# A change to a kernel

A Trainium2 kernel in Tile for eight cores. Each change is traced through the code before it is run; then its result is given, and at the end why.

## The inputs

From the reference program:

~~~python
kernel_name = 'mk_seq_preln_d1_jaxref_r8_61f6dc'
_drawn_inputs = setup_float32
def setup_float32(seed: int=0):
    np.random.seed(seed)
    _w = jnp.asarray
    def _L0_attn_setup():
        import jax, jax.numpy as jnp
        import numpy as np
        N_HEADS = 16
        HEAD_DIM = 64
        ROPE_THETA = 10000.0
        EPS = 1e-06
        def _rmsnorm(x, w):
            rms = jnp.sqrt(jnp.mean(jnp.square(x), axis=-1, keepdims=True) + EPS)
            return x / rms * w
        def _rope(x, cos, sin):
            x1, x2 = jnp.split(x, 2, axis=-1)
            return jnp.concatenate([x1 * cos - x2 * sin, x1 * sin + x2 * cos], axis=-1)
        key = jax.random.key(0)
        ks = jax.random.split(key, 3)
        B, T, C = (2, 256, 128)
        x = jax.random.normal(ks[0], (B, T, C), dtype=jnp.float32)
        wqkv = jax.random.normal(ks[1], (3 * N_HEADS * HEAD_DIM, C), dtype=jnp.float32) * C ** (-0.5)
        wo = jax.random.normal(ks[2], (C, N_HEADS * HEAD_DIM), dtype=jnp.float32) * (N_HEADS * HEAD_DIM) ** (-0.5)
        q_norm_w = jnp.ones((HEAD_DIM,), dtype=jnp.float32)
        k_norm_w = jnp.ones((HEAD_DIM,), dtype=jnp.float32)
        return {'x': x, 'wqkv': wqkv, 'wo': wo, 'q_norm_w': q_norm_w, 'k_norm_w': k_norm_w}
    _L0_attn_in = _L0_attn_setup()
    def _L0_ffn_setup():
        import math
        import jax, jax.numpy as jnp
        import numpy as np
        NUM_EXPERTS = 16
        TOP_K = 2
        CAPACITY_FACTOR = 1.25
        key = jax.random.key(0)
        k1, k2, k3, k4 = jax.random.split(key, 4)
        d, dff, E = (128, 512, NUM_EXPERTS)
        x = jax.random.normal(k1, (4, 256, d), dtype=jnp.float32)
        router_w = jax.random.normal(k2, (E, d), dtype=jnp.float32) * d ** (-0.5)
        router_b = jnp.zeros((E,), dtype=jnp.float32)
        w1 = jax.random.normal(k3, (E, d, dff), dtype=jnp.float32) * 0.02
        b1 = jnp.zeros((E, dff), dtype=jnp.float32)
        w2 = jax.random.normal(k4, (E, dff, d), dtype=jnp.float32) * 0.02
        b2 = jnp.zeros((E, d), dtype=jnp.float32)
        return {'x': x, 'router_w': router_w, 'router_b': router_b, 'w1': w1, 'b1': b1, 'w2': w2, 'b2': b2}
    _L0_ffn_in = _L0_ffn_setup()
    _d = {'L0_attn_x': _L0_attn_in['x'], 'L0_attn_wqkv': _L0_attn_in['wqkv'], 'L0_attn_wo': _L0_attn_in['wo'], 'L0_attn_q_norm_w': _L0_attn_in['q_norm_w'], 'L0_attn_k_norm_w': _L0_attn_in['k_norm_w'], 'L0_ffn_router_w': _L0_ffn_in['router_w'], 'L0_ffn_router_b': _L0_ffn_in['router_b'], 'L0_ffn_w1': _L0_ffn_in['w1'], 'L0_ffn_b1': _L0_ffn_in['b1'], 'L0_ffn_w2': _L0_ffn_in['w2'], 'L0_ffn_b2': _L0_ffn_in['b2']}
    _x0 = _d['L0_attn_x']
    _d['L0_attn_x'] = jax.random.normal(jax.random.fold_in(jax.random.key(0), 1), (8, 512, 128), dtype=_x0.dtype)
    del _x0
    return _d
def setup_float32(seed=0):
    import zlib
    import numpy as np
    out = dict(_drawn_inputs(seed))
    spreads = {'L0_attn_q_norm_w': (1.0, 0.2),
     'L0_attn_k_norm_w': (1.0, 0.2),
     'L0_ffn_router_b': (0.0, 0.294),
     'L0_ffn_b1': (0.0, 0.455),
     'L0_ffn_b2': (0.0, 0.1)}
    factors = {}
    for name, (base, spread) in spreads.items():
        noise = np.random.default_rng([zlib.crc32(name.encode()), seed]).standard_normal(out[name].shape)
        drawn = base * np.exp(spread * noise) if base else spread * noise
        out[name] = jnp.asarray(drawn.astype(out[name].dtype))
    for name, factor in factors.items():
        out[name] = (out[name] * factor).astype(out[name].dtype)
    return out
def setup_inputs():
    return {k: jnp.asarray(v).astype(jnp.bfloat16) for k, v in setup_float32(0).items()}
~~~

## The kernel

This version passes the check below.

~~~python
import numpy as np
import ml_dtypes
import concourse.bass as bass
import concourse.tile as tile
from concourse import mybir
BF = mybir.dt.bfloat16
F32 = mybir.dt.float32
ALU = mybir.AluOpType
ACTF = mybir.ActivationFunctionType
AX = mybir.AxisListType
T, C, H, D, E, F = 512, 128, 16, 64, 16, 512
NT = T // 128
CAP = 640
def input_shard_spec():
    return {"L0_attn_x": (("core_a", "core_b", "hbm"), None, None)}
def _consts():
    p = np.arange(128)
    ident = np.eye(128)
    blk = (p[:, None] // 32 == p[None, :] // 32) / 64.0
    tri = (p[None, :] >= p[:, None]).astype(np.float64)
    su = (p[:, None] < p[None, :]).astype(np.float64)
    ones = np.ones((128, 128))
    ind = (p[:, None] // 32 == np.arange(4)[None, :]) / 64.0
    pad = np.zeros((128, 4))
    inv = 1.0 / 10000.0 ** (np.arange(0, 64, 2, dtype=np.float32) / 64)
    fr = np.arange(T, dtype=np.float32)[None, :] * inv[p % 32][:, None]
    allc = np.concatenate([ident, blk, tri, su, ones, ind, pad, np.cos(fr), np.sin(fr)], 1)
    return allc.astype(ml_dtypes.bfloat16)
def kernel(tc: tile.TileContext, ins: dict, outs: list) -> None:
    nc = tc.nc
    x, wqkv, wo = ins["L0_attn_x"], ins["L0_attn_wqkv"], ins["L0_attn_wo"]
    qw, kw = ins["L0_attn_q_norm_w"], ins["L0_attn_k_norm_w"]
    rw, rb = ins["L0_ffn_router_w"], ins["L0_ffn_router_b"]
    w1, b1, w2, b2 = ins["L0_ffn_w1"], ins["L0_ffn_b1"], ins["L0_ffn_w2"], ins["L0_ffn_b2"]
    out = outs[0]
    cb_d = nc.inline_tensor(_consts(), name="kconst_bf")
    rm_d = nc.inline_tensor(np.tril(np.ones((8, 8), np.float32), -1), name="kconst_rank")
    idf_d = nc.inline_tensor(np.eye(128, dtype=np.float32), name="kconst_idf")
    from contextlib import ExitStack
    ET = mybir.EngineType
    with ExitStack() as st:
        cp = st.enter_context(tc.sbuf_pool(name="const", bufs=1))
        wk = st.enter_context(tc.sbuf_pool(name="work", bufs=2))
        st.enter_context(tc.manual_schedule(engines={ET.PE, ET.Activation, ET.DVE, ET.Pool}))
        ps = ExitStack()
        ps_s = ps.enter_context(tc.psum_pool(name="ps_s", bufs=2))
        ps_o = ps.enter_context(tc.psum_pool(name="ps_o", bufs=1))
        ps_m = ps.enter_context(tc.psum_pool(name="ps_m", bufs=2))
        V, S, P, X = nc.vector, nc.scalar, nc.gpsimd, nc.tensor
        zt = cp.tile([128, 512], BF, name="zt")
        V.memset(zt[:], 0.0)
        def warm(n):
            pw = ps_m.tile([128, 512], F32, name="m")
            for _ in range(n):
                X.matmul(pw[:], zt[:, 0:128], zt[:], start=True, stop=True)
        warm(8)
        xs = cp.tile([128, NT, C], BF, name="xs")
        nc.sync.dma_start(out=xs[:], in_=x.rearrange("b (p j) c -> p (b j) c", j=NT))
        wrow = cp.tile([4, 32], BF, name="wrow")
        S.dma_start(out=wrow[0:2, :], in_=qw.rearrange("(h i) -> h i", h=2))
        S.dma_start(out=wrow[2:4, :], in_=kw.rearrange("(h i) -> h i", h=2))
        S.preload_act_table_set("natural_log_exp_and_others")
        cb = cp.tile([128, 648], BF, name="cb")
        nc.sync.dma_start(out=cb[:], in_=cb_d[:, 0:648])
        wqk = cp.tile([128, 4, 2, 2, C], BF, name="wqk")
        def load_qk(g):
            for n in range(2):
                for h in range(2):
                    src = wqkv[1024 * n + 256 * g:1024 * n + 256 * g + 256, :].rearrange("(j h i) c -> h j i c", j=4, h=2)[h]
                    nc.sync.dma_start(out=wqk[:, g, n, h, :], in_=src)
        load_qk(0)
        cs = cp.tile([128, 1024], BF, name="cs")
        nc.sync.dma_start(out=cs[:], in_=cb_d[:, 648:648 + 1024])
        wvs = cp.tile([128, 8, C], BF, name="wvs")
        nc.sync.dma_start(out=wvs[:], in_=wqkv[2048:3072, :].rearrange("(n p) c -> p n c", p=128))
        for g in range(1, 4):
            load_qk(g)
        wosb = cp.tile([128, 8, 128], BF, name="wosb")
        nc.sync.dma_start(out=wosb[:], in_=wo.rearrange("c (n e) -> c n e", e=128))
        b1sb = cp.tile([64, 128], BF, name="b1sb")
        nc.sync.dma_start(out=b1sb[:], in_=b1.rearrange("e (k f) -> (e k) f", f=128))
        idf = cp.tile([128, 128], F32, name="idf")
        nc.sync.dma_start(out=idf[:], in_=idf_d[:, :])
        rwsb = cp.tile([16, C], BF, name="rwsb")
        nc.sync.dma_start(out=rwsb[:], in_=rw[:, :])
        rbs = cp.tile([1, E], BF, name="rbs")
        nc.sync.dma_start(out=rbs[:], in_=rb.rearrange("(o e) -> o e", o=1))
        b2sb = cp.tile([16, 128], BF, name="b2sb")
        nc.sync.dma_start(out=b2sb[:], in_=b2[:, :])
        w1sb = cp.tile([128, E, F], BF, name="w1sb")
        w2sb = cp.tile([128, E, 4, C], BF, name="w2sb")
        for q in range(4):
            nc.sync.dma_start(out=w1sb[:, 4 * q:4 * q + 4], in_=w1.rearrange("e d f -> d e f")[:, 4 * q:4 * q + 4])
            nc.sync.dma_start(out=w2sb[:, 4 * q:4 * q + 4], in_=w2.rearrange("e (k p) d -> p e k d", p=128)[:, 4 * q:4 * q + 4])
        ident, blk, tri, su, ones = (cb[:, 128 * i:128 * i + 128] for i in range(5))
        cos, sin = cs[:, 0:512], cs[:, 512:1024]
        pid = nc.gpsimd.partition_id()
        rmask = cp.tile([128, 8], F32, name="rmask")
        nc.gpsimd.dma_start(out=rmask[:], in_=rm_d[bass.ds(pid, 1), :].broadcast_to([128, 8]))
        va = cp.tile([128, NT, H, 65], BF, name="va")
        P.memset(va[:, :, :, 64:65], 1.0)
        st6 = wk.tile([128, NT, 6], F32, name="l1st")
        mv = wk.tile([128, NT, 2], F32, name="l1mv")
        rs = wk.tile([128, NT], F32, name="l1rs")
        for t in range(NT):
            V.bn_stats(out=st6[:, t, :], in_=xs[:, t, :])
        for t in range(NT):
            V.bn_aggr(out=mv[:, t, :], in_=st6[:, t, :])
        S.activation(out=rs[:], in_=mv[:, :, 1], func=ACTF.Ln, bias=1e-5)
        S.activation(out=rs[:], in_=rs[:], func=ACTF.Exp, scale=-0.5)
        wexp = cp.tile([4, 4, 32], BF, name="wexp")
        V.tensor_copy(wexp[:], wrow[:].unsqueeze(1).broadcast_to([4, 4, 32]))
        wf = cp.tile([128, 4], F32, name="wf")
        pr = ps_m.tile([128, 4], F32, name="m")
        X.matmul(pr[:], wexp[:].rearrange("k j i -> k (j i)"), ident[0:4, 0:4], start=True, stop=True)
        xn = cp.tile([128, NT, C], BF, name="xn")
        for t in range(NT):
            (V if t < 3 else P).tensor_scalar(out=xn[:, t, :], in0=xs[:, t, :], scalar1=mv[:, t, 0:1], scalar2=rs[:, t:t + 1], op0=ALU.subtract, op1=ALU.mult)
        S.copy(wf[:], pr[:])
        tab = cp.tile([128, 4, 2, 512], BF, name="tab")
        def table(eng, i):
            tr, hf = ((cos, 0), (sin, 1), (sin, 0), (cos, 1))[i]
            for n in range(2):
                eng.tensor_scalar(out=tab[:, i, n, :], in0=tr, scalar1=wf[:, 2 * n + hf:2 * n + hf + 1], scalar2=0.125 if n == 0 else 1.0, op0=ALU.mult, op1=ALU.mult)
        wqT = cp.tile([128, 4, 2, 2, 128], BF, name="wqT")
        def trans_qk(g, evac):
            pw = ps_m.tile([128, 512], BF, name="m")
            for n in range(4):
                X.transpose(pw[:, 128 * n:128 * n + 128], wqk[:, g, n // 2, n % 2, :], ident)
            evac(wqT[:, g].rearrange("c n h m -> c (n h m)"), pw[:])
        xT = cp.tile([128, T], BF, name="xT")
        pt = ps_m.tile([128, 512], BF, name="m")
        for t in range(NT):
            X.transpose(pt[:, 128 * t:128 * t + 128], xn[:, t, :], ident)
        V.tensor_copy(xT[:].rearrange("c (p j) -> c j p", j=NT), pt[:].rearrange("c (j p) -> c j p", j=NT))
        trans_qk(0, S.copy)
        table(P, 1)
        table(V, 0)
        table(V, 2)
        table(V, 3)
        wvT = cp.tile([128, 1024], BF, name="wvT")
        def trans_v(b, evac):
            pw = ps_m.tile([128, 512], BF, name="m")
            for n in range(4):
                X.transpose(pw[:, 128 * n:128 * n + 128], wvs[:, 4 * b + n, :], ident)
            evac(wvT[:, 512 * b:512 * b + 512], pw[:])
        def v_proj(t, b, evac):
            pv = ps_m.tile([128, 512], F32, name="m")
            X.matmul(pv[:], xT[:, 128 * t:128 * t + 128], wvT[:, 512 * b:512 * b + 512], start=True, stop=True)
            evac(va[:, t, 8 * b:8 * b + 8, 0:64], pv[:].rearrange("p (h d) -> p h d", d=64))
        woT = cp.tile([128, 8, 128], BF, name="woT")
        rwT = cp.tile([128, 16], F32, name="rwT")
        b1T = cp.tile([128, 64], F32, name="b1T")
        def trans_wo(b, evac):
            pw = ps_m.tile([128, 512], BF, name="m")
            for n in range(4):
                X.transpose(pw[:, 128 * n:128 * n + 128], wosb[:, 4 * b + n, :], ident)
            evac(woT[:, 4 * b:4 * b + 4].rearrange("c n e -> c (n e)"), pw[:])
        def trans_small():
            pr = ps_m.tile([128, 16], BF, name="m")
            X.transpose(pr[:], rwsb[:], ident[0:16, 0:16])
            V.tensor_copy(rwT[:], pr[:])
            pr = ps_m.tile([128, 64], BF, name="m")
            X.transpose(pr[:], b1sb[:], ident[0:64, 0:64])
            V.tensor_copy(b1T[:], pr[:])
        oT = cp.tile([128, 8, T], BF, name="oT")
        RAa = cp.tile([128, 4, 2, 512], BF, name="RAa")
        RBa = cp.tile([128, 4, 2, 512], BF, name="RBa")
        offs = [0, 512, 896, 1152]
        G = [dict() for _ in range(4)]
        def proj(g, hf, evq, evk):
            d = G[g]
            qkx = d["qk%d" % hf] = wk.tile([128, 2, 512], BF, name="qk%d" % hf)
            for n, ev in enumerate((evq, evk)):
                pq = ps_m.tile([128, 512], F32, name="m")
                X.matmul(pq[:], wqT[:, g, n, hf, :], xT[:], start=True, stop=True)
                ev(qkx[:, n, :], pq[:])
        def square(g, hf):
            d = G[g]
            sq = d["sq%d" % hf] = wk.tile([128, 2, 512], BF, name="sq%d" % hf)
            V.tensor_mul(sq[:], d["qk%d" % hf][:], d["qk%d" % hf][:])
        def rope(g):
            d = G[g]
            A, B = d["qk0"], d["qk1"]
            d["t"] = ta, tb, td, te = [wk.tile([128, 2, 512], BF, name=nm) for nm in ("ta", "tb", "td", "te")]
            P.tensor_mul(tb[:], B[:], tab[:, 1])
            V.tensor_mul(ta[:], A[:], tab[:, 0])
            V.tensor_mul(td[:], A[:], tab[:, 2])
            V.tensor_mul(te[:], B[:], tab[:, 3])
        def ssq(g, n):
            d = G[g]
            d["p%d" % n] = pss = ps_m.tile([128, 512], F32, name="m")
            for hf in range(2):
                X.matmul(pss[:], blk, d["sq%d" % hf][:, n, :], start=hf == 0, stop=hf == 1)
        def ln(g, n):
            d = G[g]
            if n == 0:
                d["ln"] = wk.tile([128, 2, 512], F32, name="ln")
            S.activation(out=d["ln"][:, n, :], in_=d["p%d" % n][:], func=ACTF.Ln, bias=1e-6)
        def rstd(g):
            d = G[g]
            d["rr"] = wk.tile([128, 2, 512], BF, name="rr")
            S.activation(out=d["rr"][:], in_=d["ln"][:], func=ACTF.Exp, scale=-0.5)
        def fin_a(g):
            d = G[g]
            ta, tb, td, te = d["t"]
            V.tensor_add(td[:], td[:], te[:])
        def fin_b(g, eng):
            ta, tb, td, te = G[g]["t"]
            eng.tensor_sub(ta[:], ta[:], tb[:])
        def fin_c(g):
            d = G[g]
            ta, tb, td, te = d["t"]
            V.tensor_mul(RBa[:, g], td[:], d["rr"][:])
            V.tensor_mul(RAa[:, g], ta[:], d["rr"][:])
        def scores(g, j):
            d = G[g]
            if j == 0:
                d["pT"] = wk.tile([128, 4, 1280], BF, name="pT")
            pT = d["pT"]
            w = T - 128 * j
            sp = [ps_s.tile([128, 2, 512], F32, name="s") for _ in range(2)]
            for hf, R in enumerate((RBa, RAa)):
                for h in range(4):
                    b = 32 * h
                    X.matmul(sp[h // 2][:, h % 2, 0:w], R[b:b + 32, g, 1, 128 * j:128 * j + 128], R[b:b + 32, g, 0, 128 * j:T], start=hf == 0, stop=hf == 1, tile_position=(b, 0))
            for hp in range(2):
                S.activation(out=pT[:, 2 * hp:2 * hp + 2, offs[j]:offs[j] + w], in_=sp[hp][:, :, 0:w], func=ACTF.Exp)
        def sel(g, j):
            v = G[g]["pT"][:, :, offs[j]:offs[j] + 128]
            P.affine_select(out=v, in_=v, pattern=[[0, 4], [1, 128]], compare_op=ALU.is_ge, fill=0.0, base=0, channel_multiplier=-1)
        def pv(g, i):
            d = G[g]
            if i == 0:
                d["ob"] = wk.tile([128, 4, 4, 64], BF, name="ob")
            if i % 2 == 0:
                d["po"] = ps_o.tile([128, 2, 512], F32, name="o")
            pov = d["po"][:, :, 0:260].rearrange("p u (h d) -> p u h d", d=65)
            for h in range(4):
                for j in range(i + 1):
                    o = offs[j] + 128 * (i - j)
                    X.matmul(pov[:, i % 2, h, :], d["pT"][:, h, o:o + 128], va[:, j, 4 * g + h, :], start=j == 0, stop=j == i)
        def norm(g, ip):
            d = G[g]
            pov = d["po"][:, :, 0:260].rearrange("p u (h d) -> p u h d", d=65)
            rd = wk.tile([128, 2, 4], F32, name="rd")
            V.reciprocal(rd[:], pov[:, :, :, 64])
            V.tensor_mul(d["ob"][:, 2 * ip:2 * ip + 2], pov[:, :, :, 0:64], rd[:].unsqueeze(3).broadcast_to([128, 2, 4, 64]))
        def pvt(g, ip, last=False):
            d = G[g]
            pt = ps_m.tile([128, 2, 256], BF, name="m")
            for i in range(2):
                for n in range(2):
                    X.transpose(pt[:, n, 128 * i:128 * i + 128], d["ob"][:, 2 * ip + i, 2 * n:2 * n + 2, :].rearrange("p h d -> p (h d)"), ident)
            V.tensor_copy(oT[:, 2 * g:2 * g + 2, 256 * ip:256 * ip + 256], pt[:])
        vc, sc = V.tensor_copy, S.copy
        def proj2(g, hf, pool, nm, evac):
            d = G[g]
            qkx = d["qk%d" % hf] = wk.tile([128, 2, 512], BF, name="qk%d" % hf)
            pq = pool.tile([128, 2, 512], F32, name=nm)
            for n in range(2):
                X.matmul(pq[:, n, :], wqT[:, g, n, hf, :], xT[:], start=True, stop=True)
            evac(qkx[:], pq[:])
        def v_pair(t, b, evac):
            pv = ps_o.tile([128, 2, 512], F32, name="o")
            for u in range(2):
                X.matmul(pv[:, u, :], xT[:, 128 * (t + u):128 * (t + u) + 128], wvT[:, 512 * b:512 * b + 512], start=True, stop=True)
            evac(va[:, t:t + 2, 8 * b:8 * b + 8, 0:64], pv[:].rearrange("p t (h d) -> p t h d", d=64))
        d = G[0]
        proj2(0, 0, ps_s, "s", sc)
        proj2(0, 1, ps_s, "s", vc)
        trans_qk(1, sc)
        square(0, 0)
        d["sq1"] = wk.tile([128, 2, 512], BF, name="sq1")
        S.activation(out=d["sq1"][:], in_=d["qk1"][:], func=ACTF.Square)
        rope(0)
        warm(3)
        trans_v(0, sc)
        ssq(0, 0)
        ssq(0, 1)
        ln(0, 0)
        ln(0, 1)
        rstd(0)
        fin_a(0)
        fin_b(0, V)
        fin_c(0)
        proj2(1, 0, ps_o, "o", sc)
        proj(1, 1, sc, sc)
        square(1, 0)
        square(1, 1)
        trans_qk(2, sc)
        warm(6)
        def wo_part(lo, hi, px, stop=False):
            for t in range(NT):
                for n in range(lo, hi):
                    X.matmul(px[:, t, :], oT[:, n, t:T:NT], woT[:, n, :], start=n == 0 and t == 0, stop=stop and t == NT - 1 and n == hi - 1)
        px = None
        for g in range(4):
            n, m, p = g + 1, g + 2, g - 1
            scores(g, 0)
            if n < 4:
                ssq(n, 0)
                ssq(n, 1)
                rope(n)
                ln(n, 0)
                ln(n, 1)
                fin_b(n, P)
            sel(g, 0)
            if p >= 1:
                pvt(p - 1, 1)
            if p >= 0:
                pv(p, 0)
                pv(p, 1)
                norm(p, 0)
            else:
                v_pair(0, 0, sc)
            if g == 3:
                trans_small()
            scores(g, 1)
            if n < 4:
                rstd(n)
                fin_a(n)
            sel(g, 1)
            if p >= 0:
                pv(p, 2)
                pv(p, 3)
                if g == 3:
                    norm(p, 1)
                pvt(p, 0)
            else:
                v_pair(2, 0, sc)
            if g == 1:
                trans_qk(3, vc)
            scores(g, 2)
            if m < 4:
                proj(m, 0, sc, vc)
            sel(g, 2)
            if n < 4:
                fin_c(n)
            if m < 4:
                square(m, 0)
            if g == 1:
                trans_v(1, sc)
            if g == 2:
                v_proj(0, 1, sc)
                v_proj(1, 1, vc)
                trans_wo(0, sc)
            if g == 3:
                pvt(p, 1)
                pv(3, 0)
                pv(3, 1)
                norm(3, 0)
                px = ps_m.tile([128, NT, C], F32, name="m")
                wo_part(0, 4, px)
            scores(g, 3)
            sel(g, 3)
            if m < 4:
                proj(m, 1, sc, vc)
                square(m, 1)
            if g == 2:
                v_proj(2, 1, sc)
                v_proj(3, 1, vc)
                trans_wo(1, sc)
            if p >= 0 and g < 3:
                norm(p, 1)
            if g == 3:
                wo_part(4, 6, px)
        pv(3, 2)
        pv(3, 3)
        norm(3, 1)
        pvt(3, 0)
        pvt(3, 1)
        x2 = cp.tile([128, NT, C], F32, name="x2")
        xn2 = cp.tile([128, NT, C], F32, name="xn2")
        st6 = wk.tile([128, NT, 6], F32, name="l2st")
        mv = wk.tile([128, NT, 2], F32, name="l2mv")
        rs = wk.tile([128, NT], F32, name="l2rs")
        wo_part(6, 8, px, True)
        V.tensor_add(x2[:], px[:], xs[:])
        for t in range(NT):
            V.bn_stats(out=st6[:, t, :], in_=x2[:, t, :])
        for t in range(NT):
            V.bn_aggr(out=mv[:, t, :], in_=st6[:, t, :])
        S.activation(out=rs[:], in_=mv[:, :, 1], func=ACTF.Ln, bias=1e-5)
        S.activation(out=rs[:], in_=rs[:], func=ACTF.Exp, scale=-0.5)
        S.preload_act_table_set("gelu_and_others")
        for t in range(NT):
            (P if t == 0 else V).tensor_scalar(out=xn2[:, t, :], in0=x2[:, t, :], scalar1=mv[:, t, 0:1], scalar2=rs[:, t:t + 1], op0=ALU.subtract, op1=ALU.mult)
        x2Tf = cp.tile([128, T], F32, name="x2Tf")
        x2T = cp.tile([128, T], BF, name="x2T")
        pt = ps_m.tile([128, 512], F32, name="m")
        for t in (1, 2, 3, 0):
            X.transpose(pt[:, 128 * t:128 * t + 128], xn2[:, t, :], idf[:])
        S.copy(x2T[:], pt[:])
        V.tensor_copy(x2Tf[:], pt[:])
        ps.close()
        ps_h = st.enter_context(tc.psum_pool(name="ps_h", bufs=4))
        ps_y = st.enter_context(tc.psum_pool(name="ps_y", bufs=3))
        ps_r = st.enter_context(tc.psum_pool(name="ps_r", bufs=1))
        HT = {}
        def up(e, k):
            if k == 0:
                HT[e] = wk.tile([128, 4, T], BF, name="hT")
            ph = ps_h.tile([128, 512], F32, name="h")
            X.matmul(ph[:], w1sb[:, e, 128 * k:128 * k + 128], x2T[:], start=True, stop=True)
            S.activation(out=HT[e][:, k, :], in_=ph[:], func=ACTF.Gelu, bias=b1T[:, 4 * e + k:4 * e + k + 1])
        PY = {}
        def down(e, t):
            if t == 0:
                PY[e] = ps_y.tile([128, NT, C], F32, name="y")
            for k in range(4):
                X.matmul(PY[e][:, t, :], HT[e][:, k, 128 * t:128 * t + 128], w2sb[:, e, k, :], start=k == 0, stop=k == 3)
        def accum(e):
            for t in range(NT):
                V.scalar_tensor_tensor(out=acc[:, t, :], in0=PY[e][:, t, :], scalar=gt[:, t, e:e + 1], in1=acc[:, t, :], op0=ALU.mult, op1=ALU.add)
        for k in range(4):
            up(0, k)
        pl = ps_r.tile([128, NT, E], F32, name="r")
        for t in range(NT):
            X.matmul(pl[:, t, :], ones[0:1, :], rbs[:], start=True, stop=False)
            X.matmul(pl[:, t, :], x2Tf[:, 128 * t:128 * t + 128], rwT[:], start=False, stop=True)
        lg = cp.tile([128, NT, E], F32, name="lg")
        V.tensor_copy(lg[:], pl[:])
        m8 = cp.tile([128, NT, 8], F32, name="m8")
        for t in range(NT):
            V.max(out=m8[:, t, :], in_=lg[:, t, :])
        mask = cp.tile([128, NT, E], BF, name="mask")
        V.tensor_tensor(out=mask[:], in0=lg[:], in1=m8[:, :, 1:2].broadcast_to([128, NT, E]), op=ALU.is_ge)
        lsh = cp.tile([128, NT, E], F32, name="lsh")
        ms = cp.tile([128, NT], F32, name="ms")
        V.tensor_add(ms[:], m8[:, :, 0], m8[:, :, 1])
        V.scalar_tensor_tensor(out=lsh[:], in0=ms[:].unsqueeze(2).broadcast_to([128, NT, E]), scalar=-0.5, in1=lg[:], op0=ALU.mult, op1=ALU.add)
        pos = cp.tile([128, NT, E], F32, name="pos")
        pm = cp.tile([128, NT, E], F32, name="pm")
        den = cp.tile([128, NT], F32, name="den")
        gt = cp.tile([128, NT, E], F32, name="gt")
        acc = cp.tile([128, NT, C], F32, name="acc")
        pe_ = cp.tile([128, NT, E], F32, name="pe_")
        cnt = cp.tile([128, E], F32, name="cnt")
        call = cp.tile([128, 8, E], F32, name="call")
        def router_a():
            S.activation(out=pe_[:], in_=lsh[:], func=ACTF.Tanh)
            pc = ps_r.tile([128, E], F32, name="r")
            for t in range(NT):
                X.matmul(pc[:], ones, mask[:, t, :], start=t == 0, stop=t == NT - 1)
            V.tensor_copy(cnt[:], pc[:])
            with tc.collective(replica_groups=[list(range(8))], shared_outs=[call[:]], sems=1) as cc:
                (recv,) = cc.sems
                inc = cc.remote_dma_broadcast_einops(call[:], cnt[:], remote_sem=recv, repeat="R p f -> S p R f")
                cc.wait_inc(recv, inc, acquire=[call[:]])
            pp = ps_r.tile([128, NT, E], F32, name="r")
            for t in range(NT):
                for u in range(NT):
                    X.matmul(pp[:, t, :], su, mask[:, u, :], start=u == 0, stop=t == 0 and u == NT - 1)
                for u in range(t):
                    X.matmul(pp[:, t, :], ident, mask[:, u, :], start=False, stop=u == t - 1)
            V.tensor_copy(pos[:], pp[:])
            V.scalar_tensor_tensor(out=pm[:], in0=pe_[:], scalar=1.0, in1=mask[:], op0=ALU.add, op1=ALU.mult)
            V.reduce_sum(out=den[:], in_=pm[:], axis=AX.X)
        def router_b():
            cm = cp.tile([128, 8, E], F32, name="cm")
            V.tensor_mul(cm[:], call[:], rmask[:].unsqueeze(2).broadcast_to([128, 8, E]))
            off = cp.tile([128, E], F32, name="off")
            V.reduce_sum(out=off[:], in_=cm[:].rearrange("p r e -> p e r"), axis=AX.X)
            V.tensor_add(pos[:], pos[:], off[:].unsqueeze(1).broadcast_to([128, NT, E]))
            V.scalar_tensor_tensor(out=gt[:], in0=pos[:], scalar=float(CAP), in1=pm[:], op0=ALU.is_lt, op1=ALU.mult)
            ks = cp.tile([128, NT], F32, name="ks")
            V.reduce_sum(out=ks[:], in_=gt[:], axis=AX.X)
            V.scalar_tensor_tensor(out=ks[:], in0=den[:], scalar=1e-9, in1=ks[:], op0=ALU.mult, op1=ALU.add)
            V.reciprocal(ks[:], ks[:])
            V.tensor_mul(gt[:], gt[:], ks[:].unsqueeze(2).broadcast_to([128, NT, E]))
        def router_c():
            gT = cp.tile([16, T], BF, name="gT")
            pg = ps_r.tile([16, T], F32, name="r")
            for t in range(NT):
                X.transpose(pg[:, 128 * t:128 * t + 128], gt[:, t, :], idf[:])
            V.tensor_copy(gT[:], pg[:])
            pb = ps_r.tile([128, NT, C], F32, name="r")
            for t in range(NT):
                X.matmul(pb[:, t, :], gT[:, 128 * t:128 * t + 128], b2sb[:], start=True, stop=True)
            V.tensor_add(acc[:], pb[:], x2[:])
        for k in range(4):
            up(1, k)
        for e in range(E):
            for t in range(NT):
                if e and e + 1 < E:
                    up(e + 1, t)
                down(e, t)
            if e == 0:
                router_a()
            if e == 2:
                router_b()
                router_c()
                accum(0)
                accum(1)
                accum(2)
            if e > 2:
                accum(e)
        ob_ = cp.tile([128, NT, C], BF, name="ob_")
        V.tensor_copy(ob_[:], acc[:])
        every = cp.tile([128, 8, NT * C], BF, name="every")
        with tc.collective(replica_groups=[list(range(8))], shared_outs=[every[:]], sems=1) as cc:
            (recv,) = cc.sems
            inc = cc.remote_dma_broadcast_einops(every[:], ob_[:].rearrange("p t c -> p (t c)"), remote_sem=recv, repeat="R p f -> S p R f")
            cc.wait_inc(recv, inc, acquire=[every[:]])
        ov = out.rearrange("b (p j) c -> p b (j c)", j=NT)
        for r in range(2):
            nc.sync.dma_start(out=ov[:, 4 * r:4 * r + 4], in_=every[:, 4 * r:4 * r + 4])
~~~

## The check

Each version is built for the chip and then run in the instruction-level simulator with its race detector on. The run must end, and the outputs must be finite and agree with the reference within bounds. A version can fail by a data race, a semaphore race, a deadlock, NaN or inf, wrong values, a read of memory that it has not written, or a refusal by the build. The simulator fills memory that was never written with NaN and refuses most reads of bytes that still belong to an earlier tile. Tile gives a tile its slot at its first write; tiles of one tag take their slots in the order in which the code first writes them, while other ready work may be reordered; a deadlock over slots is found when the kernel is built.

## Change 1, to the kernel above

~~~diff
--- before.py
+++ after.py
@@ -5,12 +5,14 @@
 from concourse import mybir
 BF = mybir.dt.bfloat16
 F32 = mybir.dt.float32
+I32 = mybir.dt.int32
 ALU = mybir.AluOpType
 ACTF = mybir.ActivationFunctionType
 AX = mybir.AxisListType
 T, C, H, D, E, F = 512, 128, 16, 64, 16, 512
 NT = T // 128
 CAP = 640
+LIMIT = 60.0
 def input_shard_spec():
     return {"L0_attn_x": (("core_a", "core_b", "hbm"), None, None)}
 def _consts():
@@ -40,7 +42,8 @@
     ET = mybir.EngineType
     with ExitStack() as st:
         cp = st.enter_context(tc.sbuf_pool(name="const", bufs=1))
-        wk = st.enter_context(tc.sbuf_pool(name="work", bufs=2))
+        wks = ExitStack()
+        wk = wks.enter_context(tc.sbuf_pool(name="work", bufs=2))
         st.enter_context(tc.manual_schedule(engines={ET.PE, ET.Activation, ET.DVE, ET.Pool}))
         ps = ExitStack()
         ps_s = ps.enter_context(tc.psum_pool(name="ps_s", bufs=2))
@@ -294,6 +297,18 @@
             for t in range(NT):
                 for n in range(lo, hi):
                     X.matmul(px[:, t, :], oT[:, n, t:T:NT], woT[:, n, :], start=n == 0 and t == 0, stop=stop and t == NT - 1 and n == hi - 1)
+        am = cp.tile([4, 1], BF, name="am")
+        V.tensor_reduce(out=am[:], in_=wrow[:], op=ALU.max, axis=AX.X, apply_absolute_value=True)
+        pam = ps_m.tile([1, 4], F32, name="m")
+        X.matmul(pam[:], am[:], ident[0:4, 0:4], start=True, stop=True)
+        amx = cp.tile([1, 4], F32, name="amx")
+        V.tensor_copy(amx[:], pam[:])
+        bq = cp.tile([1, 2], F32, name="bq")
+        V.reduce_max(out=bq[:], in_=amx[:].rearrange("o (n h) -> o n h", n=2), axis=AX.X)
+        bd2 = cp.tile([1, 1], F32, name="bd2")
+        V.tensor_mul(bd2[:], bq[:, 0:1], bq[:, 1:2])
+        flag = cp.tile([1, 1], I32, name="flag")
+        V.tensor_scalar(out=flag[:], in0=bd2[:], scalar1=LIMIT / 8.0, scalar2=None, op0=ALU.is_gt)
         px = None
         for g in range(4):
             n, m, p = g + 1, g + 2, g - 1
@@ -316,6 +331,7 @@
                 v_pair(0, 0, sc)
             if g == 3:
                 trans_small()
+                unsafe = nc.values_load(flag[:], engines=(ET.PE, ET.Activation, ET.DVE, ET.Pool, ET.SP), min_val=0, max_val=1)
             scores(g, 1)
             if n < 4:
                 rstd(n)
@@ -376,6 +392,51 @@
         mv = wk.tile([128, NT, 2], F32, name="l2mv")
         rs = wk.tile([128, NT], F32, name="l2rs")
         wo_part(6, 8, px, True)
+        fks = ExitStack()
+        fk = fks.enter_context(tc.sbuf_pool(name="fall", bufs=1))
+        with tc.If(unsafe > 0):
+            with tc.For_i(0, 4, 1) as gi:
+                Rg = fk.tile([128, 2, 2, 512], BF, name="fR")
+                V.tensor_copy(Rg[:, 0], RAa[:, bass.ds(gi, 1)].rearrange("p g n t -> p (g n) t"))
+                V.tensor_copy(Rg[:, 1], RBa[:, bass.ds(gi, 1)].rearrange("p g n t -> p (g n) t"))
+                vg = fk.tile([128, NT, 4, 65], BF, name="fv")
+                for j in range(NT):
+                    V.tensor_copy(vg[:, j], va[:, j, bass.ds(gi * 4, 4), :])
+                fob = fk.tile([128, 4, 4, 64], BF, name="ob")
+                for i in range(NT):
+                    w = 128 * (i + 1)
+                    for h in range(4):
+                        b = 32 * h
+                        sp = ps_s.tile([128, 2, 512], F32, name="s")
+                        for hf in range(2):
+                            X.matmul(sp[:, 0, 0:w], Rg[b:b + 32, hf, 0, 128 * i:128 * i + 128], Rg[b:b + 32, hf, 1, 0:w], start=hf == 0, stop=hf == 1, tile_position=(b, 0))
+                        sb = fk.tile([128, 512], F32, name="fs")
+                        V.tensor_copy(sb[:, 0:w], sp[:, 0, 0:w])
+                        P.affine_select(out=sb[:, w - 128:w], in_=sb[:, w - 128:w], pattern=[[-1, 128]], compare_op=ALU.is_ge, fill=-1e30, base=0, channel_multiplier=1)
+                        nm = fk.tile([128, 1], F32, name="fm")
+                        V.reduce_max(out=nm[:], in_=sb[:, 0:w], axis=AX.X)
+                        V.tensor_scalar(out=nm[:], in0=nm[:], scalar1=-1.0, scalar2=None, op0=ALU.mult)
+                        pb_ = fk.tile([128, 512], BF, name="fp")
+                        S.activation(out=pb_[:, 0:w], in_=sb[:, 0:w], func=ACTF.Exp, bias=nm[:])
+                        ptp = ps_o.tile([128, 512], BF, name="o")
+                        for j in range(i + 1):
+                            X.transpose(ptp[:, 128 * j:128 * j + 128], pb_[:, 128 * j:128 * j + 128], ident)
+                        pts = fk.tile([128, 512], BF, name="ft")
+                        V.tensor_copy(pts[:, 0:w], ptp[:, 0:w])
+                        po = ps_s.tile([128, 2, 512], F32, name="s")
+                        for j in range(i + 1):
+                            X.matmul(po[:, 0, 0:65], pts[:, 128 * j:128 * j + 128], vg[:, j, h, :], start=j == 0, stop=j == i)
+                        rd = fk.tile([128, 1], F32, name="frd")
+                        V.reciprocal(rd[:], po[:, 0, 64:65])
+                        V.tensor_scalar(out=fob[:, i, h], in0=po[:, 0, 0:64], scalar1=rd[:], scalar2=None, op0=ALU.mult)
+                for ip in range(2):
+                    pt = ps_o.tile([128, 2, 256], BF, name="o")
+                    for i in range(2):
+                        for n in range(2):
+                            X.transpose(pt[:, n, 128 * i:128 * i + 128], fob[:, 2 * ip + i, 2 * n:2 * n + 2, :].rearrange("p h d -> p (h d)"), ident)
+                    V.tensor_copy(oT[:, bass.ds(gi * 2, 2), 256 * ip:256 * ip + 256], pt[:])
+            wo_part(0, 8, px, True)
+        fks.close()
         V.tensor_add(x2[:], px[:], xs[:])
         for t in range(NT):
             V.bn_stats(out=st6[:, t, :], in_=x2[:, t, :])
@@ -394,13 +455,16 @@
         S.copy(x2T[:], pt[:])
         V.tensor_copy(x2Tf[:], pt[:])
         ps.close()
+        wks.close()
+        mp = st.enter_context(tc.sbuf_pool(name="moe", bufs=1))
+        hp = st.enter_context(tc.sbuf_pool(name="hp", bufs=2))
         ps_h = st.enter_context(tc.psum_pool(name="ps_h", bufs=4))
         ps_y = st.enter_context(tc.psum_pool(name="ps_y", bufs=3))
         ps_r = st.enter_context(tc.psum_pool(name="ps_r", bufs=1))
         HT = {}
         def up(e, k):
             if k == 0:
-                HT[e] = wk.tile([128, 4, T], BF, name="hT")
+                HT[e] = hp.tile([128, 4, T], BF, name="hT")
             ph = ps_h.tile([128, 512], F32, name="h")
             X.matmul(ph[:], w1sb[:, e, 128 * k:128 * k + 128], x2T[:], start=True, stop=True)
             S.activation(out=HT[e][:, k, :], in_=ph[:], func=ACTF.Gelu, bias=b1T[:, 4 * e + k:4 * e + k + 1])
@@ -419,25 +483,25 @@
         for t in range(NT):
             X.matmul(pl[:, t, :], ones[0:1, :], rbs[:], start=True, stop=False)
             X.matmul(pl[:, t, :], x2Tf[:, 128 * t:128 * t + 128], rwT[:], start=False, stop=True)
-        lg = cp.tile([128, NT, E], F32, name="lg")
+        lg = mp.tile([128, NT, E], F32, name="lg")
         V.tensor_copy(lg[:], pl[:])
-        m8 = cp.tile([128, NT, 8], F32, name="m8")
+        m8 = mp.tile([128, NT, 8], F32, name="m8")
         for t in range(NT):
             V.max(out=m8[:, t, :], in_=lg[:, t, :])
-        mask = cp.tile([128, NT, E], BF, name="mask")
+        mask = mp.tile([128, NT, E], BF, name="mask")
         V.tensor_tensor(out=mask[:], in0=lg[:], in1=m8[:, :, 1:2].broadcast_to([128, NT, E]), op=ALU.is_ge)
-        lsh = cp.tile([128, NT, E], F32, name="lsh")
-        ms = cp.tile([128, NT], F32, name="ms")
+        lsh = mp.tile([128, NT, E], F32, name="lsh")
+        ms = mp.tile([128, NT], F32, name="ms")
         V.tensor_add(ms[:], m8[:, :, 0], m8[:, :, 1])
         V.scalar_tensor_tensor(out=lsh[:], in0=ms[:].unsqueeze(2).broadcast_to([128, NT, E]), scalar=-0.5, in1=lg[:], op0=ALU.mult, op1=ALU.add)
-        pos = cp.tile([128, NT, E], F32, name="pos")
-        pm = cp.tile([128, NT, E], F32, name="pm")
-        den = cp.tile([128, NT], F32, name="den")
-        gt = cp.tile([128, NT, E], F32, name="gt")
-        acc = cp.tile([128, NT, C], F32, name="acc")
-        pe_ = cp.tile([128, NT, E], F32, name="pe_")
-        cnt = cp.tile([128, E], F32, name="cnt")
-        call = cp.tile([128, 8, E], F32, name="call")
+        pos = mp.tile([128, NT, E], F32, name="pos")
+        pm = mp.tile([128, NT, E], F32, name="pm")
+        den = mp.tile([128, NT], F32, name="den")
+        gt = mp.tile([128, NT, E], F32, name="gt")
+        acc = mp.tile([128, NT, C], F32, name="acc")
+        pe_ = mp.tile([128, NT, E], F32, name="pe_")
+        cnt = mp.tile([128, E], F32, name="cnt")
+        call = mp.tile([128, 8, E], F32, name="call")
         def router_a():
             S.activation(out=pe_[:], in_=lsh[:], func=ACTF.Tanh)
             pc = ps_r.tile([128, E], F32, name="r")
@@ -458,19 +522,19 @@
             V.scalar_tensor_tensor(out=pm[:], in0=pe_[:], scalar=1.0, in1=mask[:], op0=ALU.add, op1=ALU.mult)
             V.reduce_sum(out=den[:], in_=pm[:], axis=AX.X)
         def router_b():
-            cm = cp.tile([128, 8, E], F32, name="cm")
+            cm = mp.tile([128, 8, E], F32, name="cm")
             V.tensor_mul(cm[:], call[:], rmask[:].unsqueeze(2).broadcast_to([128, 8, E]))
-            off = cp.tile([128, E], F32, name="off")
+            off = mp.tile([128, E], F32, name="off")
             V.reduce_sum(out=off[:], in_=cm[:].rearrange("p r e -> p e r"), axis=AX.X)
             V.tensor_add(pos[:], pos[:], off[:].unsqueeze(1).broadcast_to([128, NT, E]))
             V.scalar_tensor_tensor(out=gt[:], in0=pos[:], scalar=float(CAP), in1=pm[:], op0=ALU.is_lt, op1=ALU.mult)
-            ks = cp.tile([128, NT], F32, name="ks")
+            ks = mp.tile([128, NT], F32, name="ks")
             V.reduce_sum(out=ks[:], in_=gt[:], axis=AX.X)
             V.scalar_tensor_tensor(out=ks[:], in0=den[:], scalar=1e-9, in1=ks[:], op0=ALU.mult, op1=ALU.add)
             V.reciprocal(ks[:], ks[:])
             V.tensor_mul(gt[:], gt[:], ks[:].unsqueeze(2).broadcast_to([128, NT, E]))
         def router_c():
-            gT = cp.tile([16, T], BF, name="gT")
+            gT = mp.tile([16, T], BF, name="gT")
             pg = ps_r.tile([16, T], F32, name="r")
             for t in range(NT):
                 X.transpose(pg[:, 128 * t:128 * t + 128], gt[:, t, :], idf[:])
@@ -496,9 +560,9 @@
                 accum(2)
             if e > 2:
                 accum(e)
-        ob_ = cp.tile([128, NT, C], BF, name="ob_")
+        ob_ = mp.tile([128, NT, C], BF, name="ob_")
         V.tensor_copy(ob_[:], acc[:])
-        every = cp.tile([128, 8, NT * C], BF, name="every")
+        every = mp.tile([128, 8, NT * C], BF, name="every")
         with tc.collective(replica_groups=[list(range(8))], shared_outs=[every[:]], sems=1) as cc:
             (recv,) = cc.sems
             inc = cc.remote_dma_broadcast_einops(every[:], ob_[:].rearrange("p t c -> p (t c)"), remote_sem=recv, repeat="R p f -> S p R f")
~~~

### Trace

**Step 1. The hunks.**
- `I32` and `LIMIT = 60.0` are new names.
- Pool `work` moves to its own stack `wks`.
- Before the main loop come `am`, `pam` (PSUM tag `m`), `amx`, `bq`, `bd2` and `flag`.
- At `g == 3`, `values_load(flag[:])` runs on five engines.
- After `wo_part(6, 8, px, True)` comes pool `fall`, an `If(unsafe > 0)` holding `For_i(0, 4, 1)`, tags `s` and `o`, a rewrite of `oT`, and a second full `wo_part` into `px`.
- After `ps.close()` come `wks.close()` and pools `moe` and `hp`. `hT` moves to `hp`; the router tiles, `acc`, `call`, `ob_` and `every` move to `moe`.

**Step 2. Are the shapes and operands of the flag chain legal?**
`wrow` is [4, 32]: rows 0 and 1 from `qw`, rows 2 and 3 from `kw`, by two DMAs, so all four rows are written. The reduce gives `am` [4, 1] in bf16. A maximum of bf16 magnitudes is exact in bf16, so nothing is accumulated at low precision. Whether the builder accepts the keyword `apply_absolute_value` is not in the printed lines.
`X.matmul(pam[:], am[:], ident[0:4, 0:4])` has K=4, M=1, N=4, giving [1, 4] on partition 0, both operands starting at partition 0. VectorE copies it to `amx`; the view [1, 2, 2] reduces to `bq` [1, 2]; the product is `bd2`. `flag` is int32 in SBUF, where an output dtype of 0 or 1 is exact. Each name is written before its read.

**Step 3. Can `pam` upset the slots of tag `m`?**
`ps_m` has two one-bank slots. Before `pam`, `trans_qk(2, sc)` is evacuated by ScalarE and the tile of `warm(6)` has no reader. `pam` is written by one matmul and freed by `V.tensor_copy(amx[:], pam[:])`. VectorE waits only for that matmul, which waits only for `ident`, `am` and a free slot. No later TensorE work is needed to free it, so there is no cycle.

**Step 4. Which way does the branch go?**
The threshold is 60/8 = 7.5. The norm weights are exp(0.2·noise) over 64 draws; even a draw of 3 gives about 1.82, and the product about 3.3. Thus `flag` is 0 and the body is skipped in the check. All cores hold the same weights, so all take the same side. The body must still build.

**Step 5. Who writes the value of `unsafe`, and on which engines?**
`flag` is written by VectorE before the loop and loaded at `g == 3`. Tile sees a write and reads of one tile and adds the waits. PE, Activation, DVE, Pool and SP all receive it, so each sequencer has its own copy for the branch. The internals of `values_load` are not printed.

**Step 6. Does the fallback body build without a slot cycle?**
Take `gi`, i=0, h=0. `sp` takes one `s` slot, two matmuls write [128, 128], and VectorE copies it to `sb`, which frees `sp`. Pool masks, VectorE takes the maximum, ScalarE writes `pb_`, TensorE transposes into `ptp` (tag `o`, the only slot), VectorE copies to `pts`, and `po` takes an `s` slot, freed by the last `tensor_scalar`.
At a middle trip, i=1, h=2, w=256, `sb` needs its single slot: the last reader is the prior exponential, issued earlier. At i=3, h=3, w=512, `sp[:, 0, 0:512]` is one bank. Afterwards the two `pt` tiles use `o` in turn. Every tile is freed by work written before its successor. The earlier owners of `s` and `o`, `scores(3, 3)` and `norm(3, 1)`, are finished with by work before the branch.

**Step 7. Are the body's operands legal?**
`RAa[:, bass.ds(gi, 1)]` becomes [128, 2, 512], equal to `Rg[:, 0]`. `va[:, j, bass.ds(gi * 4, 4), :]` is [128, 4, 65], equal to `vg[:, j]`. The last `gi`=3 reaches head 15 and `oT` columns 6 and 7. Pool's `affine_select` acts on `sb`, which is SBUF, so the page on PSUM, which denies GpSimd that memory, is respected. The transposes go from bf16 to bf16 PSUM. Row tile `b` matches the operands' start partition, and consecutive heads do not share a bank in flight, since `po` and VectorE reads lie between.

**Step 8. Does the second `wo_part` corrupt `px`?**
The first group runs parts 0–4, 4–6 and 6–8, with `start` at t=0, n=0 only. On the skipped path `px` keeps that result, as before. On the taken path t=0, n=0 starts again; the Trainium skill (PSUM) states that this clears the written-bits of the whole bank, so t=1, n=0 overwrites. `px` is one bank, 4·128·4 = 2048 bytes. `V.tensor_add(x2[:], px[:], xs[:])` follows both paths.

**Step 9. Does SBUF still fit?**
`const` is about 107,000 bytes per partition, `work` about 70,000 and `fall` about 12,300: near 189,000, against about 208 KiB (212,992) in the SBUF page. After `work` closes, `moe` plus `hp` need only about 23,500. The margin exceeds 20,000 bytes.

**Step 10. Does any tile outlive `work`?**
The last `work` tiles are `st6`, `mv` and `rs`; `st6` is last read to make `mv`, the other two to make `xn2`, before `wks.close()`. `up` now draws from `hp`. No later line calls `wk.tile`. Pools close in reverse order: `fall`, the PSUM group, `work`. A first write in `moe` or `hp` must wait for the old owners, which Tile records as releases.

**Step 11. Can a peer write `call` or `every` too early?**
These now lie where `work` lay, so a fast core could write into a slow core's `work` tiles. Both are named in `shared_outs`, and a collective carries ready signals for which peers wait. The signal stands for a write to the tile, so it follows the release of the old bytes. The builder's code for `tc.collective` is not printed. By the time of `every`, the old data are long dead.

**Step 12. Weighing.**
No fault was found. The riskiest new access is the remote write of `call` into former `work` bytes, closed by `shared_outs=[call[:]]`. The remaining doubt is the builder's handling of `values_load` and of a loop inside the branch under the manual schedule. The forecast is a pass, with the branch not taken and values unchanged.

Verdict before the run: it passes the check (chance of passing: 76 in 100).

### Result

The version passed the check.

## Why change 1 passed

A near version deadlocked:

~~~text
concourse.bass_interp.DeadlockException: Deadlock detected!
Tile m_1414 (needed by I-993, BassTileLoopBlock from kernel.py::398) is waiting for a slot of tag 'm' (without tag= or offset=, a tile's tag is its name) of pool 'ps_m' (bufs=2); only 1 of that tag's slots is held (by m_894), but this control-flow block can't start until as many are free as its body uses.
If the tiles on a line above must be live at the same time, raise bufs= for their tag or give some of them another tag.
Core 0 deadlocked waiting for tile slot m_1414 (space=PSUM, bytes=262144, tag=Some("m_ps_m_109")) in instruction I-993
[cut]
~~~

From that version to this one:

~~~diff
--- before.py
+++ after.py
@@ -332,5 +332,5 @@
             if g == 3:
                 trans_small()
-                unsafe = nc.values_load(flag[:], engines=(ET.PE, ET.Activation, ET.DVE, ET.Pool), min_val=0, max_val=1)
+                unsafe = nc.values_load(flag[:], engines=(ET.PE, ET.Activation, ET.DVE, ET.Pool, ET.SP), min_val=0, max_val=1)
             scores(g, 1)
             if n < 4:
@@ -431,5 +431,5 @@
                         V.tensor_scalar(out=fob[:, i, h], in0=po[:, 0, 0:64], scalar1=rd[:], scalar2=None, op0=ALU.mult)
                 for ip in range(2):
-                    pt = ps_m.tile([128, 2, 256], BF, name="m")
+                    pt = ps_o.tile([128, 2, 256], BF, name="o")
                     for i in range(2):
                         for n in range(2):
~~~

The place most easily broken is the branch at `with tc.If(unsafe > 0)`, holding `with tc.For_i(0, 4, 1) as gi`. The rule comes from the message: such a block "can't start until as many are free as its body uses", and whatever is live across it keeps its slot.

`px` is a tile of tag `m` in `ps_m` (`bufs=2`). It is written before the branch and read after it by `V.tensor_add(x2[:], px[:], xs[:])`, so its slot cannot come free. The near version wrote `pt = ps_m.tile([128, 2, 256], BF, name="m")` twice per trip. The message shows one slot held by `m_894` (likely `px`) and the block waiting for `m_1414`; two needed with one held never fits.

Here `pt = ps_o.tile([128, 2, 256], BF, name="o")` leaves tag `m` out of the loop. Tag `o` has one slot, last held by the tile of `pv(3, 2)` and `pv(3, 3)` and freed by `norm(3, 1)` before the branch. Tag `s` has two slots, freed by the exponentials of `scores(3, 3)`.

The flag stays 0 with these weights, so the run does not exercise the fallback's values; those are not run.

On a chip. No chip run of this version is shown, and a pass in the simulator leaves that open.

The trace in hindsight. The forecast was right. Step 6 decided it: tags `s` and `o` have their earlier owners finished before the branch. It reasoned tile by tile, though, and never stated that a loop block needs its slots free at once, nor that `px` holds a slot of `m` throughout.

Steps 2, 5 and 11 leaned on unprinted builder code; the pass settles that the builder takes `apply_absolute_value` and `values_load`.

To carry over. When a loop or branch is added under Tile, list the tiles live across it that its body does not use, and check per pool tag that the slots they leave cover what the block's body uses (at most `bufs`), because the block must have these slots before it starts.
